# A change to a kernel

A Trainium2 kernel in raw Bass. Each change is traced through the code before it is run; then its result is given, and at the end why.

## The inputs

From the reference program:

~~~python
kernel_name = 'mk_adaln_ffn_d1_seqx_r4_ede8f9'
_drawn_inputs = setup_inputs
def setup_inputs(seed: int=0):
    np.random.seed(seed)
    _w = jnp.asarray
    def _rec_inputs():
        import jax
        import jax.numpy as jnp
        _rk = jax.random.key(seed)
        x = -0.000125 + 0.9999 * jax.random.normal(jax.random.fold_in(_rk, 1), (32, 256, 256), jnp.float32)
        _lenS = 256 - jax.random.randint(jax.random.fold_in(_rk, 7), (32,), 0, max(1, 256 // 4) + 1, jnp.int32)
        _lenS2 = 256 - jax.random.randint(jax.random.fold_in(_rk, 8), (32,), 0, max(1, 256 // 4) + 1, jnp.int32)
        cond_1024 = 0.00513981 + 1.0024 * jax.random.normal(jax.random.fold_in(_rk, 11), (32, 256), jnp.float32)
        return (x, cond_1024)
    x, cond_1024 = _rec_inputs()
    def _L0_cond_setup():
        import jax, jax.numpy as jnp
        import numpy as np
        IN_FEATURES = 256
        OUT_FEATURES = 256
        BATCH = 32
        SEQ = 256
        EPS = 1e-08
        key = jax.random.key(seed)
        k1, k2, k3 = jax.random.split(key, 3)
        Efou = jax.random.normal(k1, (BATCH, SEQ, IN_FEATURES), dtype=jnp.float32)
        y = jax.random.normal(k2, (BATCH, IN_FEATURES), dtype=jnp.float32)
        weight = jax.random.normal(k3, (IN_FEATURES, OUT_FEATURES), dtype=jnp.float32)
        return {'Efou': Efou, 'y': y, 'weight': weight}
    _L0_cond_all = _L0_cond_setup()
    _L0_cond_in = {k: v for k, v in _L0_cond_all.items() if k in ('weight',)}
    del _L0_cond_all
    def _L0_ffn_setup():
        import jax, jax.numpy as jnp
        import numpy as np
        B, S, D = (4, 512, 256)
        EXP = 4
        H = EXP * D
        E = 8
        TOP_K = 2
        key = jax.random.key(seed)
        ks = jax.random.split(key, 8)
        scale1 = 1.0 / np.sqrt(D)
        scale2 = 1.0 / np.sqrt(H)
        x = jax.random.normal(ks[0], (B, S, D), dtype=jnp.float32)
        W1 = jax.random.uniform(ks[1], (E, D, H), jnp.float32, -scale1, scale1)
        b1 = jax.random.uniform(ks[2], (E, H), jnp.float32, -scale1, scale1)
        W2 = jax.random.uniform(ks[3], (E, H, D), jnp.float32, -scale2, scale2)
        b2 = jax.random.uniform(ks[4], (E, D), jnp.float32, -scale2, scale2)
        Wr = jax.random.uniform(ks[5], (D, E), jnp.float32, -scale1, scale1)
        br = jax.random.uniform(ks[6], (E,), jnp.float32, -scale1, scale1)
        return {'input_emb': x, 'W1': W1, 'b1': b1, 'W2': W2, 'b2': b2, 'Wr': Wr, 'br': br}
    _L0_ffn_all = _L0_ffn_setup()
    _L0_ffn_in = {k: v for k, v in _L0_ffn_all.items() if k in ('W1', 'b1', 'W2', 'b2', 'Wr', 'br')}
    del _L0_ffn_all
    return {'x': x, 'cond_1024': cond_1024, 'L0_cond_weight': _L0_cond_in['weight'], 'L0_ffn_W1': _L0_ffn_in['W1'], 'L0_ffn_b1': _L0_ffn_in['b1'], 'L0_ffn_W2': _L0_ffn_in['W2'], 'L0_ffn_b2': _L0_ffn_in['b2'], 'L0_ffn_Wr': _L0_ffn_in['Wr'], 'L0_ffn_br': _L0_ffn_in['br']}
def setup_inputs(seed=0):
    import zlib
    import numpy as np
    out = dict(_drawn_inputs(seed))
    spreads = {}
    factors = {'L0_ffn_b1': 5.447, 'L0_ffn_b2': 4.419}
    for name, (base, spread) in spreads.items():
        noise = np.random.default_rng([zlib.crc32(name.encode()), seed]).standard_normal(out[name].shape)
        drawn = base * np.exp(spread * noise) if base else spread * noise
        out[name] = jnp.asarray(drawn.astype(out[name].dtype))
    for name, factor in factors.items():
        out[name] = (out[name] * factor).astype(out[name].dtype)
    return out
~~~

## The kernel

This version passes the check below. Parts that the changes do not touch are left out, as marked.

~~~python
import concourse.bass as bass
from concourse import mybir
from contextlib import ExitStack
def bass_adaln_moe_ffn(
    nc: bass.Bass,
    x: bass.AP,
    xT: bass.AP,
    condT: bass.AP,
    w: bass.AP,
    wT: bass.AP,
    wr: bass.AP,
    br: bass.AP,
    experts: bass.AP,
    b1: bass.AP,
    b2: bass.AP,
    slot_weight: bass.AP,
    out: bass.AP,
):
    f32 = mybir.dt.float32
    f32r = mybir.dt.float32r
    bf16 = mybir.dt.bfloat16
    i32 = mybir.dt.int32
    ALU = mybir.AluOpType
    ACT = mybir.ActivationFunctionType
    AX = mybir.AxisListType
    ds = bass.ds
    P = 128
    T, D = x.shape
    DC = D // P
    B = condT.shape[2]
    S = T // B
    ST = S // P
    NT = T // P
    E = br.shape[0]
    HC = b1.shape[2]
    NQ = experts.shape[1]
    CQ = HC // NQ
    QW = experts.shape[3]
    W1Q = DC * CQ * P
    TOPK = 2
    Q = (out.shape[0] - T) // P
    TB = Q * P
    UNITS = TOPK * T // P
    QB = 2
    TBT = QB * P
    NA = -(-(UNITS - 2 * E) // Q)
    LEFT = UNITS + E - 1 - Q * NA
    MAXB = NA + (LEFT + E) // QB
    NSC = Q * NA + QB * (MAXB - NA)
    MOVED = (Q - QB) * NA
    N_SPARE = -(-(NSC + Q) // Q)
    NHALF = -(-LEFT // QB)
    NJ = -(-T // TB)
    ZW = D + E
    EPS = 1e-8
    LAG = 2
    LAG_WIDE = 3
    NHP = 3
    NHX = 4
    HP = 2
    U = 8
    XG = 2
    NS = 4
    NX = 4
    NZ = 3
    NW = 4
    NXS = 6
    D_PIECES = (0, 4, 8, 16, 24, 32)
    GT = U * ST
    NG = NT // GT
    HT = NT // 2
    N_PICK = 17
    FAR = -3.0e38
    NOWHERE = 1024.0
    JW = 2 * E * 2
    TG = P // JW
    NTG = NT // TG
    HG = NTG // 2
    BG = 512 // P
    NSEG = 3 * E
    NJ1 = T // 2 // TB
    N1 = -(-(TOPK * T // 2 - E * (TB - 1)) // TB)
    NSC1 = N1 * Q
    NB_MIN = NA + -(-(UNITS - Q * NA) // QB)
    ACT_HI = (3, 6, 7)
    TAIL_HI = (3, 6, 7)
    HPT = 3
    LATE_ACT = (8, 9, 12)
    LATE_DVE = tuple(g for g in range(HG, NTG) if g not in LATE_ACT)
    HB = B // 2
    AT_RANK = HB + 3
    AT_COLUMN = HB + 12
    AT_PARTS = HB + 10
    AT_TABLE = HB + 12
    AT_WEIGHTS = HB + 13
    INIT = 8
    z_rows = nc.dram_tensor("z_rows", (T + TB, ZW), f32, kind="Internal").ap()
    d_rows = nc.dram_tensor("d_rows", (B, ZW), f32, kind="Internal").ap()
    ctx = ExitStack()
    with ctx:
        def sb(name, shape, dt, stack=ctx):
            return stack.enter_context(nc.sbuf_tensor(name, shape, dt))
        def sem(name):
            return ctx.enter_context(nc.semaphore(name))
        idx_all = sb("idx_all", [P, NSC + Q], i32)
        idx_early = sb("idx_early", [P, NSC1], i32)
        early_expert = sb("early_expert", [P, N1], i32)
        block_expert = sb("block_expert", [P, MAXB + 1], i32)
        block_segment = sb("block_segment", [P, MAXB + 1], i32)
        blocks_to = sb("blocks_to", [P, NSEG], i32)
        idx_get = sb("idx_get", [P, Q], i32)
        idx_put = sb("idx_put", [P, Q], i32)
        idx_last = sb("idx_last", [P, Q], i32)
        n_blocks = sb("n_blocks", [P, 2], i32)
        b1_all = sb("b1_all", [P, E, HC], f32)
        b2_all = sb("b2_all", [P, E, D], f32)
        ident = sb("ident", [P, P], f32)
        ident_r = sb("ident_r", [P, P], f32r)
        zero = sb("zero", [P, ZW], f32)
        start = ExitStack()
        wT_sb = sb("wT_sb", [P, DC, D], f32, start)
        w2_sb = sb("w2_sb", [P, DC, D], f32, start)
        dwr = sb("dwr", [P, 2, DC, HB, E], f32, start)
        w_sb = sb("w_sb", [P, DC, D], f32, start)
        start.close()
        raw = [sb(f"raw{k}", [P, QW], f32) for k in range(NQ)]
        early = ExitStack()
        early_row_hot = [sb(f"early_row_hot{g}", [P, TG, TOPK, P], bf16, early) for g in range(HG)]
        early.close()
        w_hi = [sb(f"w_hi{k}", [P, QW], f32r) for k in range(NQ // 2)]
        w_lo = [sb(f"w_lo{k}", [P, QW], f32r) for k in range(NQ // 2)]
        first_x = ExitStack()
        x_buf = sb("x_buf", [P, U // XG, DC, XG * S], f32, first_x)
        first_x.close()
        w_hi += [sb(f"w_hi{k}", [P, QW], f32r) for k in range(NQ // 2, NQ)]
        w_lo += [sb(f"w_lo{k}", [P, QW], f32r) for k in range(NQ // 2, NQ)]
        z_row = [sb(f"z_row{i}", [P, Q, ZW], f32) for i in range(2)]
        r_next = sb("r_next", [P, Q], f32)
        r_cur = sb("r_cur", [P, Q], f32)
        cond_sb = sb("cond_sb", [P, DC, B], f32)
        ys = sb("ys", [P, DC, B], f32)
        ys2 = sb("ys2", [P, DC, B], f32)
        wr_sb = sb("wr_sb", [P, DC, E], f32)
        v = sb("v", [P, DC, B], f32)
        root = sb("root", [P, DC, B], f32)
        tables = sb("tables", [P, 1], f32)
        rough = sb("rough", [P, DC, B], f32)
        fix = sb("fix", [P, DC, B], f32)
        dT = sb("dT", [P, DC, B], f32)
        br_rep = sb("br_rep", [P, E], f32)
        logit = sb("logit", [P, HT, E], f32)
        expo = sb("expo", [P, HT, E], f32)
        top = sb("top", [P, HT], f32)
        best = sb("best", [P, HT], f32)
        top2 = sb("top2", [P, HT], f32)
        best2 = sb("best2", [P, HT], f32)
        total2 = sb("total2", [P, HT], f32)
        inv2 = sb("inv2", [P, HT], f32)
        picks = sb("picks", [P, TOPK, NT, E], f32)
        prefer = sb("prefer", [P, E], f32)
        chosen = sb("chosen", [P, E, NT], bf16)
        before = sb("before", [P, P], bf16)
        ones_bf = sb("ones_bf", [P, P], bf16)
        ident_bf = sb("ident_bf", [P, P], bf16)
        ones = sb("ones", [P, NSEG], f32)
        carry = sb("carry", [P, E, HT], f32)
        incl = [sb(f"incl{r}", [P, E, HT], f32) for r in range(2)]
        ahead = sb("ahead", [P, E, HT], f32)
        ahead_i = sb("ahead_i", [P, E, HT], i32)
        rest_i = sb("rest_i", [P, E, HT], i32)
        col_i = sb("col_i", [P, E, NT], i32)
        mine = sb("mine", [P, TOPK, HT, E], f32)
        place = sb("place", [P, TOPK, HT], f32)
        neg_row = sb("neg_row", [P, TOPK, HT], f32)
        row = sb("row", [P, TOPK, HT], bf16)
        more = sb("more", [P, E, NJ], f32)
        count_e = sb("count_e", [P, E], f32)
        nb_e = sb("nb_e", [P, E], f32)
        full_e = sb("full_e", [P, E], f32)
        full_q = sb("full_q", [P, E], f32)
        ends = sb("ends", [P, NSEG], f32)
        full_from = sb("full_from", [P, E], f32)
        late_e = sb("late_e", [P, E], f32)
        late_end = sb("late_end", [P, E], f32)
        jump = sb("jump", [P, E], f32)
        jump_tail = sb("jump_tail", [P, E], f32)
        begin = sb("begin", [P, E], f32)
        left = sb("left", [P, E], f32)
        give = sb("give", [P, E], f32)
        given_to = sb("given_to", [P, E], f32)
        whole_q = sb("whole_q", [P, E], f32)
        short = sb("short", [P, 1], f32)
        began = sb("began", [P, NQ], f32)
        steps = sb("steps", [P, NJ], f32)
        blocks = sb("blocks", [P, MAXB + 1], f32)
        ended = sb("ended", [P, MAXB + 1], f32)
        row_no = sb("row_no", [P, 1], f32)
        iota_row = sb("iota_row", [P, P], bf16)
        iota_col = sb("iota_col", [P, NSC], f32)
        weight_j = sb("weight_j", [P, NTG], f32)
        col_j = sb("col_j", [P, NTG], f32)
        spare = sb("spare", [P, N_SPARE * Q], f32)
        free_id = sb("free_id", [P, NSC], f32)
        partial = sb("partial", [P, NTG * P], bf16)
        z_all = sb("z_all", [P, 2 * GT, ZW], f32)
        work = ExitStack()
        tie_late = sb("tie_late", [P, HT, E], f32, work)
        rest_late = sb("rest_late", [P, HT, E], f32, work)
        rank_late = sb("rank_late", [P, HT, E], f32, work)
        over_late = sb("over_late", [P, 2, TOPK, HT], f32, work)
        col_hot = sb("col_hot", [P, NTG, NSC], bf16, work)
        y_other = sb("y_other", [P, Q, D], f32, work)
        past_late = sb("past_late", [P, MAXB + 1, NSEG], f32, work)
        work.close()
        z_once = sb("z_once", [P, GT, ZW], f32)
        z_of_group = (z_all[:, GT:2 * GT, :], z_once[:], z_all[:, 0:GT, :], z_all[:, GT:2 * GT, :])
        stage_a = ExitStack()
        m_all = sb("m_all", [P, 2, DC, HB * E], f32r, stage_a)
        m_f32 = sb("m_f32", [P, DC, HB, E], f32, stage_a)
        d_sb = sb("d_sb", [B, ZW], f32, stage_a)
        d_rep = sb("d_rep", [P, 2, U, ZW], f32, stage_a)
        w_f = [sb(f"w_f{u}", [P, DC, ZW], f32, stage_a) for u in range(NW)]
        x_s = [sb(f"x_s{u}", [P, DC, S], f32, stage_a) for u in range(NS)]
        x_hi = [sb(f"x_hi{u}", [P, DC, S], f32r, stage_a) for u in range(NX)]
        x_lo = [sb(f"x_lo{u}", [P, DC, S], f32r, stage_a) for u in range(NX)]
        w_m = [sb(f"w_m{u}", [P, 2, DC, ZW], f32r, stage_a) for u in range(2)]
        stage_a.close()
        stage_b = ExitStack()
        h = [sb(f"h{i}", [P, TB], f32, stage_b) for i in range(NHP)]
        h_hi = [sb(f"h_hi{i}", [P, TB], f32r, stage_b) for i in range(NHX)]
        h_lo = [sb(f"h_lo{i}", [P, TB], f32r, stage_b) for i in range(NHX)]
        z_hi = sb("z_hi", [P, DC, TB], f32r, stage_b)
        z_lo = sb("z_lo", [P, DC, TB], f32r, stage_b)
        y = [sb("y0", [P, Q, D], f32, stage_b), y_other]
        b2_r = sb("b2_r", [P, Q, D], f32, stage_b)
        row_hot = [sb(f"row_hot{g}", [P, TG, TOPK, P], bf16, stage_b) for g in range(HG)]
        away = sb("away", [P, TG, TOPK, P], bf16, stage_b)
        hot = sb("hot", [P, TOPK, HT, 2, E, 2], bf16, stage_b)
        column = [sb(f"column{o}", [P, E, NT], f32, stage_b) for o in range(2)]
        at_first = sb("at_first", [P, E, NT], f32, stage_b)
        col_of = sb("col_of", [P, NT, 2, E, 2], bf16, stage_b)
        col_hot_early = sb("col_hot_early", [P, HG, NSC1], bf16, stage_b)
        past = sb("past", [P, N1, E], f32, stage_b)
        stage_b.close()
        in_tail = mine[:].rearrange("p k n e -> p (k n e)").rearrange("p (e n) -> p e n", e=E)
        def x_slot(j):
            if j % NXS < U // XG:
                return x_buf[:, j % NXS]
            return raw[2 + j % NXS - U // XG][:].rearrange("p (c s) -> p c s", c=DC)
        psum = ctx.enter_context(nc.psum_tensor("psum", [P, 8, 512], f32))
        bank = [psum[:, i, :] for i in range(8)]
        d_ps, dr_ps = bank[0], bank[1]
        m_ps = [bank[2 + c] for c in range(DC)]
        m_late_ps = [bank[3][:, 0:HB * E], bank[2][:, 0:HB * E]]
        z_ps = [psum[:, (4 + ST * u) % 8:(4 + ST * u) % 8 + ST, 0:ZW] for u in range(NZ)]
        def z_at(b):
            return z_ps[b % NZ if b < HB else (b + 1) % 2]
        side = bank[2]
        rank_ps = side[:, 0:E * HT].rearrange("p (e n) -> p e n", e=E)
        total_ps = side[:, E * HT:2 * E * HT].rearrange("p (e n) -> p e n", e=E)
        col_ps, table_ps = side[:, 0:NTG], side[:, NTG:NTG + NSC]
        pick_ps = bank[3].rearrange("p (k n e) -> p k n e", k=4, e=E)
        prefer_ps, bias_ps, tie_ps, rest_ps = [pick_ps[:, k] for k in range(4)]
        rank_sum_ps = bank[3][:, 0:HT * E].rearrange("p (n e) -> p n e", e=E)
        over_ps = bank[3][:, HT * E:HT * E + 2 * TOPK * HT].rearrange("p (a k n) -> p a k n", a=2, k=TOPK)
        row_ps = bank[3][:, HT * E + 2 * TOPK * HT:HT * E + 3 * TOPK * HT].rearrange("p (k n) -> p k n", k=TOPK)
        part_ps = [bank[0], bank[1], side, side]
        h_ps = [bank[i] for i in range(HPT)]
        y_ps = [bank[NHP + q] for q in range(Q)]
        zt_ps = [bank[NHP + Q + c] for c in range(DC)]
        s_in_cond = sem("s_in_cond")
        s_in_w = sem("s_in_w")
        s_in_wT = sem("s_in_wT")
        s_in_wr = sem("s_in_wr")
        s_bias = sem("s_bias")
        s_const = sem("s_const")
        s_ys = sem("s_ys")
        s_sum = sem("s_sum")
        s_v = sem("s_v")
        s_root = sem("s_root")
        s_tables = sem("s_tables")
        s_d = sem("s_d")
        s_dr = sem("s_dr")
        s_m = sem("s_m")
        s_drow = sem("s_drow")
        s_dst = sem("s_dst")
        s_drep = [sem(f"s_drep{g}") for g in range(len(D_PIECES) - 1)]
        s_w = sem("s_w")
        s_x = [sem(f"s_x{g}") for g in range(NXS)]
# ... lines 290 to 328 left out
        s_idx = sem("s_idx")
        s_raw = [sem(f"s_raw{k}") for k in range(NQ)]
        s_whi = sem("s_whi")
        s_wlo = sem("s_wlo")
# ... lines 333 to 352 left out
        N_CONST = 20
        N_FOLD = 2
        N_BIAS = 2
        N_EARLY = 2
        N_BLOCKS = 5
        def back(c, n=NHP):
            return n if c >= n else c + 1 + (HC - 1 - c) % n
        def tiles_of(b, tail):
            return QB * b + MOVED if tail else Q * b
        def by_tile(a):
            return a.rearrange("p e n -> p n e")
        def last_of(eng):
            eng.wait_ge(s_blocks, N_BLOCKS)
            return eng.value_load(n_blocks[0:1, 1:2], min_val=NB_MIN - 1 - NA, max_val=MAXB - 1 - NA) + NA
        def row_hot_at(g):
            if g < HG:
                return early_row_hot[g][:]
            return row_hot[(LATE_DVE + LATE_ACT).index(g)][:]
        def is_early(b):
            return isinstance(b, int) and b < N1
        def row_of(b):
            return z_row[b % 2] if is_early(b) else z_row[0]
        def y_at(b):
            return y[b % 2] if isinstance(b, int) and b < N1 - 1 else y[0]
        def rows_here(eng, b, tail=False):
            if tail:
                eng.wait_ge(s_get, b * (16 * QB) + 16 * (QB + MOVED + Q - QB))
            else:
                eng.wait_ge(s_get, (b + 1) * (16 * Q))
        def act_hi(b, c, tail=False):
            if tail:
                return c in TAIL_HI
            return isinstance(b, int) and b < N1 - 1 and c in ACT_HI
        def hhi_act(b, c, tail):
            if tail:
                return b * len(TAIL_HI) + (N1 - 1) * len(ACT_HI) - NA * len(TAIL_HI) + TAIL_HI.index(c) + 1
            return b * len(ACT_HI) + ACT_HI.index(c) + 1
        def expert_of(eng, b):
            if is_early(b):
                eng.wait_ge(s_early, N_EARLY)
                return eng.value_load(early_expert[0:1, b:b + 1], min_val=0, max_val=E - 1)
            if isinstance(b, int):
                eng.wait_ge(s_blocks, N_BLOCKS)
            return eng.value_load(block_expert[0:1, ds(b, 1)], min_val=0, max_val=E - 1)
        def segment_of(eng, b):
            if is_early(b):
                return eng.value_load(early_expert[0:1, b:b + 1], min_val=0, max_val=E - 1)
            return eng.value_load(block_segment[0:1, ds(b, 1)], min_val=0, max_val=NSEG - 1)
        block = ctx.enter_context(nc.Block())
        @block.sync
        def _(sp):
            sp.dma_start(w_sb[:], w.rearrange("(c p) o -> p c o", p=P)).then_inc(s_in_w, 16)
            sp.dma_start(cond_sb[:], condT).then_inc(s_in_cond, 16)
            def load_x(j):
                if j >= NXS:
                    sp.wait_ge(s_xs, (j - NXS + 1) * XG * DC)
                sp.dma_start(x_slot(j), xT[:, :, j * XG * S:(j + 1) * XG * S]).then_inc(s_x[j % NXS], 16)
            load_x(0)
            sp.dma_start(wT_sb[:], wT.rearrange("(c p) i -> p c i", p=P)).then_inc(s_in_wT, 16)
# ... lines 412 to 414 left out
            def store_z(g):
                sp.wait_ge(s_pick, (g + 1) * N_PICK)
                sp.dma_start(z_rows[ds(g * GT * P, GT * P), :].rearrange("(n p) z -> p n z", p=P),
                             z_of_group[g]).then_inc(s_zst[g], 16)
            def load_weights(e, k):
                sp.dma_start(raw[k][:], experts[e, k]).then_inc(s_raw[k], 16)
# ... lines 421 to 425 left out
            def load_d(i):
                first, end = D_PIECES[i:i + 2]
                if first >= 2 * U:
                    sp.wait_ge(s_z, first - U)
                u = first % (2 * U)
                sp.dma_start(d_rep[:, u // U, u % U:u % U + end - first].rearrange("p b z -> p (b z)"),
                             d_rows[first:end, :].rearrange("(a b) z -> a (b z)", a=1)
                             .to_broadcast([P, (end - first) * ZW])).then_inc(s_drep[i], 16)
# ... lines 434 to 456 left out
            sp.wait_ge(s_xs, B * DC)
            for k in range(2, NQ):
                load_weights(0, k)
            for q in range(Q):
                sp.dma_start(z_rows[T + q * P:T + (q + 1) * P, :], zero[:]).then_inc(s_spare, 16)
            sp.wait_ge(s_early, N_EARLY)
            for g in range(1, NSEG):
                if g == E + 1:
                    sp.wait_ge(s_blocks, N_BLOCKS)
                b = sp.value_load(blocks_to[0:1, g - 1:g], min_val=0, max_val=MAXB)
                for k in range(NQ):
                    sp.wait_ge(s_raw[k], g * 16)
                    sp.wait_ge(s_wlo, b * NQ + k + 1)
                    load_weights(g % E, k)
            for k in range(2):
                sp.wait_ge(s_init[k], INIT // 2 * 16)
            for k in range(NQ):
                sp.wait_ge(s_raw[k], NSEG * 16)
        @block.gpsimd
        def _(pool):
# ... lines 477 to 493 left out
            pool.iota(prefer[:], pattern=[[-1, E]], base=E, channel_multiplier=0, **exact).then_inc(s_const, 1)
            pool.iota(steps[:], pattern=[[TB, NJ]], base=0, channel_multiplier=0, **exact).then_inc(s_const, 1)
            pool.iota(blocks[:], pattern=[[1, MAXB + 1]], base=0, channel_multiplier=0, **exact).then_inc(s_const, 1)
            pool.iota(iota_row[:], pattern=[[1, P]], base=0, channel_multiplier=0, **exact).then_inc(s_const, 1)
# ... lines 498 to 506 left out
            def x_lo_of(b):
                pool.wait_ge(s_xhi, b + 1)
                pool.tensor_tensor(out=x_lo[b % NX][:], in0=x_s[b % NS][:], in1=x_hi[b % NX][:].bitcast(f32),
                                   op=ALU.subtract).then_inc(s_xlo, 1)
            def router_columns(b):
                if b >= 2:
                    pool.wait_ge(s_zps, b - 1)
                pool.tensor_copy(w_m[b % 2][:, :, :, D:ZW], m_all[:, :, :, b * E:(b + 1) * E]).then_inc(s_wm, 1)
            def folded_weights(b):
                if b >= HB + NW:
                    pool.wait_ge(s_zps, b - NW + 1)
                if b in D_PIECES:
                    pool.wait_ge(s_drep[D_PIECES.index(b)], 16)
                pool.tensor_tensor(out=w_f[b % NW][:, :, 0:D], in0=w_sb[:],
                                   in1=d_rep[:, b // U % 2, b % U:b % U + 1, 0:D].to_broadcast([P, DC, D]),
                                   op=ALU.mult).then_inc(s_wf, 1)
                pool.tensor_copy(w_f[b % NW][:, :, D:ZW], m_f32[:, :, b - HB, :]).then_inc(s_wf, 1)
# ... lines 524 to 535 left out
            def fetch(b, index, rows):
                for q in range(Q):
                    pool.indirect_dma_start(
                        out=row_of(b)[:, q, :], out_offset=None, in_=rows,
                        in_offset=bass.IndirectOffsetOnAxis(ap=index[:, b * Q + q:b * Q + q + 1], axis=0)
                    ).then_inc(s_get, 16)
            def rows_written():
                for g in range(2, NG):
                    pool.wait_ge(s_zst[g], 16)
            def gather(b, tail=False):
                tiles = QB if tail else Q
                pool.tensor_copy(idx_get[:, 0:tiles], idx_all[:, ds(tiles_of(b, tail), tiles)]).then_inc(s_idxg, 1)
                pool.wait_ge(s_spare, Q * 16)
                pool.wait_ge(s_idxg, b - 1)
                for q in range(tiles):
                    pool.indirect_dma_start(
                        out=z_row[0][:, q, :], out_offset=None, in_=z_rows,
                        in_offset=bass.IndirectOffsetOnAxis(ap=idx_get[:, q:q + 1], axis=0)).then_inc(s_get, 16)
            def row_free(b):
                pool.wait_ge(s_zt, b + 1)
                pool.wait_ge(s_rnext, b + 1)
            def y_ready(b, tail=False):
                pool.wait_ge(s_y, tiles_of(b + 1, tail))
                if tail:
                    pool.wait_ge(s_put, b * (16 * QB) + 16 * (Q + MOVED))
                else:
                    pool.wait_ge(s_put, (b + 1) * (16 * Q))
            def put_early(b):
                for q in range(Q):
                    pool.indirect_dma_start(
                        out=out, out_offset=bass.IndirectOffsetOnAxis(ap=idx_early[:, b * Q + q:b * Q + q + 1], axis=0),
                        in_=y_at(b)[:, q, :], in_offset=None, compute_op=ALU.add).then_inc(s_put, 16)
            def scatter_add(b, tail=False):
                tiles = QB if tail else Q
                pool.tensor_copy(idx_put[:, 0:tiles], idx_all[:, ds(tiles_of(b, tail), tiles)]).then_inc(s_idxp, 1)
                pool.wait_ge(s_init[1], INIT // 2 * 16)
                pool.wait_ge(s_idxp, b + 1)
                for q in range(tiles):
                    pool.indirect_dma_start(
                        out=out, out_offset=bass.IndirectOffsetOnAxis(ap=idx_put[:, q:q + 1], axis=0),
                        in_=y[0][:, q, :], in_offset=None, compute_op=ALU.add).then_inc(s_put, 16)
# ... lines 577 to 627 left out
        def _(act):
            act.wait_ge(s_const, 8)
            act.activation(tables[:], zero[:, 0:1], ACT.Sqrt).then_inc(s_tables, 1)
            def x_s_of(b):
                j = b // XG
                if b % XG == 0:
                    act.wait_ge(s_x[j % NXS], (j // NXS + 1) * 16)
                for c in range(DC):
                    act.activation(x_s[b % NS][:, c, :], x_slot(j)[:, c, (b % XG) * S:(b % XG + 1) * S],
                                   ACT.Copy, scale=ys[:, c, b:b + 1]).then_inc(s_xs, 1)
            def x_hi_of(b):
                act.wait_ge(s_xs, (b + 1) * DC)
                act.activation(x_hi[b % NX][:], x_s[b % NS][:], ACT.Copy).then_inc(s_xhi, 1)
            act.wait_ge(s_ys, 1)
            def z_copy(b):
                act.wait_ge(s_zps, b + 1)
                g, u = b // U, b % U
                if b == (NG - 1) * U:
                    act.wait_ge(s_zst[0], 16)
                act.activation(z_of_group[g][:, u * ST:(u + 1) * ST, :], z_at(b), ACT.Copy).then_inc(s_zcopy, 1)
            def exps(g):
                act.wait_ge(s_pick, g * N_PICK + 3)
                act.activation(expo[:, 0:GT], logit[:, 0:GT], ACT.Exp).then_inc(s_exp, 1)
# ... lines 651 to 666 left out
            def aways(n, r, g, half):
                if half == 0 and n >= 1:
                    act.wait_ge(s_rowhot2, n)
                for t in range(half * TG // 2, (half + 1) * TG // 2):
                    for k in range(TOPK):
                        act.activation(away[:, t, k, :], iota_row[:], ACT.Abs,
                                       bias=neg_row[:, k, (g - r * HG) * TG + t:(g - r * HG) * TG + t + 1]
                                       ).then_inc(s_away, 1)
            def row_hot_of(n):
                act.wait_ge(s_part, HG)
                act.wait_ge(s_away, (n + 1) * TG * TOPK)
                act.activation(row_hot_at(LATE_ACT[n]), away[:], ACT.Relu, bias=ones[:, 0:1],
                               scale=-1.0).then_inc(s_rowhot2, 1)
            def hot_scaled(r, k):
                act.wait_ge(s_hot, 2 * (r + 1))
                act.activation(hot[:, k, :, 1], hot[:, k, :, 0], ACT.Copy, scale=row_no[:, 0:1]).then_inc(s_hot2, 1)
            def partial_of(g):
                act.wait_ge(s_part, (g // BG + 1) * BG)
                act.activation(partial[:, g * P:(g + 1) * P], part_ps[g // BG][:, (g % BG) * P:(g % BG + 1) * P],
                               ACT.Copy, scale=weight_j[:, g:g + 1]).then_inc(s_psb, 1)
            def col_of_of(r, o, a):
                act.wait_ge(s_column, 2 * r + o + 1)
                tiles = slice(0, NT if r else HT)
                act.activation(col_of[:, tiles, a, :, o], by_tile(column[o][:, :, tiles]), ACT.Copy,
                               bias=float(o)).then_inc(s_colof, 1)
            def weights_hi(b, k, seg, fresh):
                act.wait_ge(s_raw[k], seg * 16 + 16)
                if not fresh:
                    act.wait_ge(s_h2, (b - 1) * HC + (k + 1) * CQ)
                act.activation(w_hi[k][:], raw[k][:], ACT.Copy).then_inc(s_whi, 1)
            def z_hi_of(b, fresh, width=TB):
                act.wait_ge(s_zt, b + 1)
                if not fresh:
                    act.wait_ge(s_h1, b * HC)
                for c in range(DC):
                    act.activation(z_hi[:, c, 0:width], zt_ps[c][:, 0:width], ACT.Copy).then_inc(s_zhi, 1)
            def copy_x(i):
                rows = T // INIT
                act.dma_start(out[ds(i * rows, rows), :], x[ds(i * rows, rows), :]).then_inc(s_init[i * 2 // INIT], 16)
            def second_half(b, c):
# ... lines 707 to 739 left out
                if b in (8, 9) and c in (0, 2):
                    g = HG + (b - 8) * BG + c
                    partial_of(g)
                    partial_of(g + 1)
# ... lines 744 to 748 left out
            def block_of_act(b, fresh, tail=False, final=False):
                wide = tail or is_early(b)
                width, n_h = (TBT, HPT) if tail else (TB, HP)
                e = expert_of(act, b)
                seg = segment_of(act, b)
                if not final:
                    seg_next = segment_of(act, b + 1)
                for c in range(HC):
                    act.wait_ge(s_h1, b * HC + c + 1)
                    if not (fresh and c < NHP):
                        act.wait_ge(s_hlo, b * HC + c + 1 - back(c))
                    if act_hi(b, c, tail):
                        act.wait_ge(s_h2, b * HC + c + 1 - NHX)
                        act.activation(h_hi[c % NHX][:, 0:width], h_ps[c % n_h][:, 0:width], ACT.Relu,
                                       bias=b1_all[:, ds(e, 1), c]).then_inc(s_hhi_act, 1)
                    act.activation(h[c % NHP][:, 0:width], h_ps[c % n_h][:, 0:width], ACT.Relu,
                                   bias=b1_all[:, ds(e, 1), c]).then_inc(s_relu, 1)
                    if c == 0:
                        weights_hi(b, 2, seg, fresh)
                    if c == 1:
                        act.wait_ge(s_rcur, b + 1)
                        for q in range(QB if tail else Q):
                            act.activation(b2_r[:, q, :], b2_all[:, ds(e, 1), :].rearrange("p a d -> p (a d)"),
                                           ACT.Copy, scale=r_cur[:, q:q + 1]).then_inc(s_b2r, 1)
                    if c == 2:
# ... lines 774 to 788 left out
            for b in range(HB, B):
                z_copy(b)
                if b == AT_WEIGHTS:
                    act.wait_ge(s_part, HG)
                    expert_of(act, 0)
                    seg_first = segment_of(act, 0)
                    weights_hi(0, 0, seg_first, True)
                    weights_hi(0, 1, seg_first, True)
                if b == AT_COLUMN:
                    for g in range(HG):
                        partial_of(g)
                    for a in range(2):
# ... lines 801 to 818 left out
        def _(dve):
            done = {}
            def step(ins, s):
                done[s.name] = done.get(s.name, 0) + 1
                ins.then_inc(s, 1)
                dve.wait_ge(s, done[s.name])
# ... lines 825 to 829 left out
            def w_m_lo(u):
                for c in range(DC):
                    dve.tensor_tensor(out=w_m[u][:, 1, c, 0:D], in0=w_sb[:, c, :],
                                      in1=w_m[u][:, 0, c, 0:D].bitcast(f32), op=ALU.subtract).then_inc(s_w, 1)
# ... lines 834 to 847 left out
            def router_factors(n):
                some = slice(n * HB, (n + 1) * HB)
                dve.tensor_tensor(out=dwr[:, n], in0=dT[:, :, some].unsqueeze(3).to_broadcast([P, DC, HB, E]),
                                  in1=wr_sb[:].unsqueeze(2).to_broadcast([P, DC, HB, E]), op=ALU.mult).then_inc(s_d, 1)
# ... lines 852 to 866 left out
            def late_columns():
                dve.wait_ge(s_m, 2)
                for c in range(DC):
                    dve.tensor_copy(m_f32[:, c].rearrange("p b e -> p (b e)"), m_late_ps[c]).then_inc(s_mf32, 1)
                dve.wait_ge(s_mf32, DC)
                dve.tensor_copy(prefer_ps, prefer[:].unsqueeze(1).to_broadcast([P, GT, E])).then_inc(s_pickc, 1)
                dve.wait_ge(s_bias, 2 * 16)
                dve.tensor_copy(bias_ps, br_rep[:].unsqueeze(1).to_broadcast([P, GT, E])).then_inc(s_pickc, 1)
            def z_of(b):
                dve.wait_ge(s_zps, b + 1)
                g, u = b // U, b % U
                if b in D_PIECES:
                    dve.wait_ge(s_drep[D_PIECES.index(b)], 16)
                dve.tensor_tensor(out=z_of_group[g][:, u * ST:(u + 1) * ST, :], in0=z_at(b),
                                  in1=d_rep[:, g % 2, u:u + 1, :].to_broadcast([P, ST, ZW]), op=ALU.mult).then_inc(s_z, 1)
# ... lines 882 to 895 left out
                def over_e(a):
                    return a[:, 0:width].unsqueeze(2).to_broadcast([P, width, E])
# ... lines 898 to 947 left out
            PICK = ((1, 2), (3, 4), (5, 6), (7, 8), (9, 10), (11, 12), (13, 14), (15, 16, 17))
            def last(s):
                dve.wait_ge(s, done[s.name])
            def signal(ins, s):
                done[s.name] = done.get(s.name, 0) + 1
                ins.then_inc(s, 1)
            def by_expert(a, n):
                return a.unsqueeze(2).to_broadcast([P, E, n])
            def position(n, r):
# ... lines 957 to 976 left out
                if n == 6:
                    signal(dve.tensor_tensor(out=mine[:], in0=picks[:, :, half, :],
                                             in1=rank_sum.unsqueeze(1).to_broadcast([P, TOPK, HT, E]), op=ALU.mult), s_place)
                if n == 7:
                    signal(dve.tensor_reduce(place[:], mine[:], AX.X, ALU.add), s_place)
# ... lines 982 to 990 left out
                if n in (10, 11):
                    if r:
                        dve.wait_ge(s_part, HG)
                    o = 11 - n
                    dve.tensor_tensor(out=hot[:, :, :, 0, :, o], in0=picks[:, :, half, :],
                                      in1=over[:, 1 - o].unsqueeze(3).to_broadcast([P, TOPK, HT, E]),
                                      op=ALU.mult).then_inc(s_hot, 1)
                if n == 12:
                    signal(dve.tensor_single_scalar(col_i[:, :, half], ahead_i[:], P.bit_length() - 1,
                                                    op=ALU.logical_shift_right), s_place)
            def row_hot_of(r, g):
                if r:
                    dve.wait_ge(s_part, HG)
                t = (g - r * HG) * TG
                dve.tensor_tensor(out=row_hot_at(g).rearrange("p t k r -> p k t r"),
                                  in0=iota_row[:].unsqueeze(1).unsqueeze(1).to_broadcast([P, TOPK, TG, P]),
                                  in1=(row[:] if r else row_ps)[:, :, t:t + TG].unsqueeze(3).to_broadcast([P, TOPK, TG, P]),
                                  op=ALU.is_equal).then_inc(s_rowhot, 1)
            def full_blocks():
                c1 = incl[0][:, :, HT - 1]
                signal(dve.tensor_tensor(out=more[:, :, 0:NJ1], in0=by_expert(c1, NJ1),
                                         in1=steps[:, 1:NJ1 + 1].unsqueeze(1).to_broadcast([P, E, NJ1]), op=ALU.is_ge), s_block)
                last(s_block)
                signal(dve.tensor_reduce(full_e[:], more[:, :, 0:NJ1], AX.X, ALU.add), s_block)
                last(s_block)
                signal(dve.tensor_tensor_scan(ends[:, 0:E], ones[:, 0:E], full_e[:], 0.0, ALU.mult, ALU.add), s_block)
                dve.tensor_scalar(full_q[:], full_e[:], float(Q), None, ALU.mult).then_inc(s_dec, 1)
                last(s_block)
                signal(dve.tensor_tensor(out=full_from[:], in0=ends[:, 0:E], in1=full_e[:], op=ALU.subtract), s_block)
            def early_tables():
                last(s_block)
                signal(dve.tensor_tensor(out=past[:], in0=blocks[:, 0:N1].unsqueeze(2).to_broadcast([P, N1, E]),
                                         in1=ends[:, 0:E].unsqueeze(1).to_broadcast([P, N1, E]), op=ALU.is_ge), s_block)
                dve.tensor_copy(blocks_to[:, 0:E], ends[:, 0:E]).then_inc(s_early, 1)
                last(s_block)
                signal(dve.tensor_reduce(ended[:, 0:N1], past[:], AX.X, ALU.add), s_block)
                for k in range(NQ):
                    dve.memset(began[:, k:k + 1], 0.0).then_inc(s_wlo, 1)
                last(s_block)
                dve.tensor_copy(early_expert[:], ended[:, 0:N1]).then_inc(s_early, 1)
            def first_column(r):
                tiles = slice(0, NT if r else HT)
                n = NT if r else HT
                last(s_block)
                last(s_place)
                signal(dve.scalar_tensor_tensor(out=at_first[:, :, tiles], in0=by_expert(full_from[:], n), scalar=float(Q),
                                                in1=col_i[:, :, tiles], op0=ALU.mult, op1=ALU.add), s_block)
            def beyond(r, o):
                tiles = slice(0, NT if r else HT)
                n = NT if r else HT
                if r:
                    dve.wait_ge(s_colof, 4)
                dve.wait_ge(s_dec, 1)
                signal(dve.scalar_tensor_tensor(out=column[o][:, :, tiles], in0=col_i[:, :, tiles], scalar=float(o),
                                                in1=by_expert(full_q[:], n), op0=ALU.add, op1=ALU.is_ge), s_block)
            def early_column(o):
                last(s_block)
                dve.scalar_tensor_tensor(out=column[o][:, :, 0:HT], in0=column[o][:, :, 0:HT], scalar=NOWHERE,
                                         in1=at_first[:, :, 0:HT], op0=ALU.mult, op1=ALU.add).then_inc(s_column, 1)
            def late_jump(o):
                last(s_block)
                signal(dve.tensor_tensor(out=column[o][:], in0=column[o][:], in1=by_expert(jump[:], NT), op=ALU.mult), s_block)
            def from_first(o):
                last(s_block)
                signal(dve.tensor_tensor(out=column[o][:], in0=column[o][:], in1=at_first[:], op=ALU.add), s_block)
            def in_tails(o):
                signal(dve.scalar_tensor_tensor(out=in_tail, in0=col_i[:], scalar=float(o), in1=by_expert(whole_q[:], NT),
                                                op0=ALU.add, op1=ALU.is_ge), s_block)
            def tail_jump(o):
                last(s_block)
                signal(dve.tensor_tensor(out=in_tail, in0=in_tail, in1=by_expert(jump_tail[:], NT), op=ALU.mult), s_block)
            def late_column(o):
                last(s_block)
                dve.tensor_tensor(out=column[o][:], in0=column[o][:], in1=in_tail, op=ALU.add).then_inc(s_column, 1)
# ... lines 1065 to 1078 left out
            dve.wait_ge(s_hot, 2)
            for k in range(TOPK):
                dve.tensor_scalar(hot[:, k, :, 1], hot[:, k, :, 0], row_no[:, 0:1], None, ALU.mult).then_inc(s_hot2, 1)
            last(s_place)
            for g in range(HG):
                row_hot_of(0, g)
            full_blocks()
# ... lines 1086 to 1092 left out
            dve.wait_ge(s_colps, 1)
            step(dve.tensor_copy(col_j[:, 0:HG], col_ps[:, 0:HG]), s_colj)
            dve.tensor_tensor(out=col_hot_early[:], in0=iota_col[:, 0:NSC1].unsqueeze(1).to_broadcast([P, HG, NSC1]),
                              in1=col_j[:, 0:HG].unsqueeze(2).to_broadcast([P, HG, NSC1]),
                              op=ALU.is_equal).then_inc(s_colhot, 1)
            dve.wait_ge(s_tab, 1)
            dve.tensor_scalar(idx_early[:], table_ps[:, 0:NSC1], -1.0, None, ALU.add).then_inc(s_idx_early, 1)
            early_tables()
            def second_half(n):
# ... lines 1102 to 1138 left out
                if n == 36:
                    last(s_block)
                    dve.tensor_tensor(out=late_e[:], in0=nb_e[:], in1=full_e[:], op=ALU.subtract).then_inc(s_block, 1)
                    signal(dve.scalar_tensor_tensor(out=left[:], in0=nb_e[:], scalar=-float(TB), in1=count_e[:],
                                                    op0=ALU.mult, op1=ALU.add), s_block)
                    done[s_block.name] += 1
# ... lines 1145 to 1173 left out
                if n == 39:
# ... lines 1175 to 1181 left out
                    dve.tensor_tensor(out=jump[:], in0=ends[:, E - 1:2 * E - 1], in1=ends[:, 0:E],
                                      op=ALU.subtract).then_inc(s_block, 1)
                    signal(dve.scalar_tensor_tensor(out=left[:], in0=late_e[:], scalar=-float(TB), in1=count_e[:],
                                                    op0=ALU.mult, op1=ALU.add), s_block)
                    done[s_block.name] += 2
# ... lines 1187 to 1256 left out
            TURN = {2: (1, 2), 4: (3,), 5: (4, 5)}
            def weights_lo(b, k):
                dve.wait_ge(s_whi, b * NQ + k + 1)
                dve.tensor_tensor(out=w_lo[k][:], in0=raw[k][:], in1=w_hi[k][:].bitcast(f32),
                                  op=ALU.subtract).then_inc(s_wlo, 1)
            def z_lo_of(b, width=TB):
                for c in range(DC):
                    dve.wait_ge(s_zhi, b * DC + c + 1)
                    dve.tensor_tensor(out=z_lo[:, c, 0:width], in0=zt_ps[c][:, 0:width], in1=z_hi[:, c, 0:width].bitcast(f32),
                                      op=ALU.subtract).then_inc(s_zlo, 1)
            def take_weights(b, fresh, tail=False):
                tiles = QB if tail else Q
                e = expert_of(dve, b)
                rows_here(dve, b, tail)
                if not fresh:
                    dve.wait_ge(s_rcur, b)
                dve.tensor_copy(r_next[:, 0:tiles],
                                row_of(b)[:, 0:tiles, ds(e + D, 1)].rearrange("p q a -> p (q a)")).then_inc(s_rnext, 1)
            def y_of(b, counted=s_y, tail=False):
# ... lines 1276 to 1281 left out
                for q in range(tiles):
# ... lines 1283 to 1286 left out
                    dve.scalar_tensor_tensor(out=y_at(b)[:, q, :], in0=y_ps[q][:, 0:D], scalar=r_cur[:, q:q + 1],
                                             in1=b2_r[:, q, :], op0=ALU.mult, op1=ALU.add).then_inc(counted, 1)
            def weights_of_block(b, fresh, tail=False):
                dve.wait_ge(s_rnext, b + 1)
                if not fresh:
                    dve.wait_ge(s_y, tiles_of(b, tail))
                dve.tensor_copy(r_cur[:], r_next[:]).then_inc(s_rcur, 1)
            def block_of_dve(b, fresh, tail=False, final=False):
                width = TBT if tail else TB
                wide = tail or is_early(b)
                after_tail = tail and not isinstance(b, int)
# ... lines 1298 to 1304 left out
                for c in range(HC):
                    i = c % NHX
                    dve.wait_ge(s_relu, b * HC + c + 1)
                    if not (fresh and c < NHX):
                        dve.wait_ge(s_h2, b * HC + c + 1 - NHX)
                    if act_hi(b, c, tail):
                        dve.wait_ge(s_hhi_act, hhi_act(b, c, tail))
                        given += 1
                    else:
                        dve.tensor_copy(h_hi[i][:, 0:width], h[c % NHP][:, 0:width]).then_inc(s_hhi, 1 + given)
                        given = 0
                        dve.wait_ge(s_hhi, b * HC + c + 1)
                    dve.tensor_tensor(out=h_lo[i][:, 0:width], in0=h[c % NHP][:, 0:width], in1=h_hi[i][:, 0:width].bitcast(f32),
                                      op=ALU.subtract).then_inc(s_hlo, 1)
                    if c == (0 if tail else 1):
# ... lines 1320 to 1353 left out
        def _(pe):
# ... lines 1355 to 1366 left out
            def router_products(n, into):
                for ic in range(DC):
                    for c in range(DC):
                        ins = pe.matmul(into[ic][:, 0:HB * E], wT_sb[:, c, ic * P:(ic + 1) * P],
                                        dwr[:, n, c, :, :].rearrange("p b e -> p (b e)"), start=(c == 0), stop=(c == DC - 1))
                ins.then_inc(s_m, 1)
            pe.wait_ge(s_in_wT, 16)
            router_products(0, m_ps)
            def project_plain(b):
                pe.wait_ge(s_xs, (b + 1) * DC)
                pe.wait_ge(s_wf, (b - HB + 1) * N_FOLD)
                if b < HB + 2:
                    pe.wait_ge(s_z, (b - HB) * 2 + HB - 2)
                else:
                    pe.wait_ge(s_zcopy, b - HB - 1)
                for j in range(ST):
                    for c in range(DC):
                        ins = pe.matmul(z_at(b)[:, j, :], x_s[b % NS][:, c, j * P:(j + 1) * P], w_f[b % NW][:, c, :],
                                        start=(c == 0), stop=(c == DC - 1))
                ins.then_inc(s_zps, 1)
# ... lines 1387 to 1402 left out
            def ranks(r):
                half = chosen[:, :, r * HT:(r + 1) * HT]
                pe.wait_ge(s_chosen, r + 2)
                pe.matmul(rank_ps, before[:], half, start=True, stop=True).then_inc(s_rank, 1)
                pe.matmul(total_ps, ones_bf[:], half, start=True, stop=True).then_inc(s_rank, 1)
# ... lines 1408 to 1413 left out
            def parts(r, g):
                if g in LATE_ACT:
                    pe.wait_ge(s_rowhot2, LATE_ACT.index(g) + 1)
                else:
                    pe.wait_ge(s_rowhot, (tuple(range(HG)) + LATE_DVE).index(g) + 1)
                rows = row_hot_at(g)
                if g >= HG + BG:
                    pe.wait_ge(s_psb, HG + BG)
                for t in range(TG):
                    for k in range(TOPK):
                        ins = pe.matmul(part_ps[g // BG][t * JW:(t + 1) * JW, (g % BG) * P:(g % BG + 1) * P],
                                        hot[:, k, (g - r * HG) * TG + t].rearrange("p s e o -> p (s e o)"),
                                        rows[:, t, k, :], start=(k == 0), stop=(k == TOPK - 1))
                ins.then_inc(s_part, 1)
            def columns(r):
                pe.wait_ge(s_colof, 4 * (r + 1))
                for g in range(NTG if r else HG):
                    ins = pe.matmul(col_ps[:, g:g + 1],
                                    col_of[:, g * TG:(g + 1) * TG].rearrange("p t s e o -> p (t s e o)"),
                                    ident_bf[:, 0:1], start=True, stop=True)
                ins.then_inc(s_colps, 1)
            def table(r):
                groups, width = (NTG, NSC) if r else (HG, NSC1)
                pe.wait_ge(s_colhot, 1 + 4 * r)
                for g in range(groups):
                    pe.wait_ge(s_psb, g + 1)
                    ins = pe.matmul(table_ps[:, 0:width], partial[:, g * P:(g + 1) * P], (col_hot if r else col_hot_early)[:, g, :],
                                    start=(g == 0), stop=(g == groups - 1))
                ins.then_inc(s_tab, 1)
            for b in range(HB, B):
# ... lines 1444 to 1446 left out
                if b == AT_PARTS:
                    pe.wait_ge(s_hot2, TOPK)
                    for g in range(BG):
                        parts(0, g)
# ... lines 1451 to 1455 left out
            def second_half(b, c):
                if (b, c) == (3, 1):
                    ranks(1)
                if (b, c) == (7, 6):
                    pe.wait_ge(s_hot2, 2 * TOPK)
                    for g in range(HG, HG + BG):
                        parts(1, g)
# ... lines 1463 to 1470 left out
            def transpose_z(b, tail=False):
                rows_here(pe, b, tail)
                for c in range(DC):
                    for q in range(QB if tail else Q):
                        ins = pe.transpose(zt_ps[c][:, q * P:(q + 1) * P].bitcast(f32r),
                                           row_of(b)[:, q, c * P:(c + 1) * P].bitcast(f32r), ident_r[:])
                ins.then_inc(s_zt, 1)
            def w1(part, c, dc):
                o = dc * CQ * P + (c % CQ) * P
                return part[c // CQ][:, o:o + P]
            def w2(part, c):
                o = W1Q + (c % CQ) * D
                return part[c // CQ][:, o:o + D]
            def first_product(b, c, fresh, tail):
                width, n_h = (TBT, HPT) if tail else (TB, HP)
                if c % CQ == 0:
                    pe.wait_ge(s_wlo, (b + 1) * NQ + c // CQ + 1)
                if not (fresh and c < HP):
                    pe.wait_ge(s_relu, b * HC + c + 1 - (back(c, HPT) if tail else HP))
# ... lines 1490 to 1514 left out
            def block_of_pe(b, fresh, tail=False, final=False):
                lag = LAG_WIDE if tail or is_early(b) else LAG
                for c in range(HC):
                    if c == (4 if fresh else 4 if tail else 2) and not final:
                        transpose_z(b + 1, tail)
                    first_product(b, c, fresh, tail)
                    if c >= lag:
                        second_product(b, c - lag, fresh, tail)
                    if is_early(b):
                        second_half(b, c)
                for c in range(HC - lag, HC):
                    second_product(b, c, fresh, tail)
# ... lines 1527 to 1536 left out
def kernel(**inputs):
# ... lines 1538 to 1541 left out
    P = 128
    Q = 3
    a = {k: _np.asarray(v) for k, v in inputs.items()}
    x = a["x"]
    B, S, D = x.shape
    w = a["L0_cond_weight"]
    W1, W2 = a["L0_ffn_W1"], a["L0_ffn_W2"]
    E, _, H = W1.shape
    HC, DC, NQ = H // P, D // P, 4
# ... lines 1551 to 1564 left out
    NT = B * S // P
    JW = 4 * E
# ... lines 1567 to 1571 left out
    args = [nc.dram_tensor(k, v.shape, _mybir.dt.from_np(v.dtype), kind="ExternalInput").ap()
            for k, v in arrays.items()]
    out = nc.dram_tensor("out", (B * S + Q * P, D), _mybir.dt.from_np(x.dtype), kind="ExternalOutput").ap()
# ... lines 1575 to 1578 left out
~~~

## The check

Each version is built for the chip and then run in the instruction-level simulator with its race detector on. The run must end, and the outputs must be finite and agree with the reference within bounds. A version can fail by a data race, a semaphore race, a deadlock, NaN or inf, wrong values, a read of memory that it has not written, or a refusal by the build. The simulator fills memory that was never written with NaN and refuses most reads of bytes that still belong to an earlier tile. The race detector takes semaphore waits and drains, with what follows from them, as order. Queue order serves between TensorE's matmuls and transposes, except in the row-tile case below; on another engine it does not order a compute instruction's write after an earlier compute instruction's read, whatever the distance. It also counts as data races, when nothing orders them, two engines on one PSUM bank and 32-partition quadrant, reads included; two matmuls from different row tiles of one tiling mode into one bank and quadrant; and two Pool instructions in which different Q7 cores both read or both write the same 16 partitions, the cores being counted from each operand's start partition. A wait on an engine's compute instruction covers its earlier compute instructions. Most reads of SBUF or PSUM bytes last written under another tensor's name are refused, padding included.

## Change 1, to the kernel above

~~~diff
--- before.py
+++ after.py
@@ -129,11 +129,6 @@
         early.close()
         w_hi = [sb(f"w_hi{k}", [P, QW], f32r) for k in range(NQ // 2)]
         w_lo = [sb(f"w_lo{k}", [P, QW], f32r) for k in range(NQ // 2)]
-        first_x = ExitStack()
-        x_buf = sb("x_buf", [P, U // XG, DC, XG * S], f32, first_x)
-        first_x.close()
-        w_hi += [sb(f"w_hi{k}", [P, QW], f32r) for k in range(NQ // 2, NQ)]
-        w_lo += [sb(f"w_lo{k}", [P, QW], f32r) for k in range(NQ // 2, NQ)]
         z_row = [sb(f"z_row{i}", [P, Q, ZW], f32) for i in range(2)]
         r_next = sb("r_next", [P, Q], f32)
         r_cur = sb("r_cur", [P, Q], f32)
@@ -219,6 +214,7 @@
         m_f32 = sb("m_f32", [P, DC, HB, E], f32, stage_a)
         d_sb = sb("d_sb", [B, ZW], f32, stage_a)
         d_rep = sb("d_rep", [P, 2, U, ZW], f32, stage_a)
+        x_buf = sb("x_buf", [P, U // XG, DC, XG * S], f32, stage_a)
         w_f = [sb(f"w_f{u}", [P, DC, ZW], f32, stage_a) for u in range(NW)]
         x_s = [sb(f"x_s{u}", [P, DC, S], f32, stage_a) for u in range(NS)]
         x_hi = [sb(f"x_hi{u}", [P, DC, S], f32r, stage_a) for u in range(NX)]
@@ -226,11 +222,8 @@
         w_m = [sb(f"w_m{u}", [P, 2, DC, ZW], f32r, stage_a) for u in range(2)]
         stage_a.close()
         stage_b = ExitStack()
-        h = [sb(f"h{i}", [P, TB], f32, stage_b) for i in range(NHP)]
-        h_hi = [sb(f"h_hi{i}", [P, TB], f32r, stage_b) for i in range(NHX)]
-        h_lo = [sb(f"h_lo{i}", [P, TB], f32r, stage_b) for i in range(NHX)]
-        z_hi = sb("z_hi", [P, DC, TB], f32r, stage_b)
-        z_lo = sb("z_lo", [P, DC, TB], f32r, stage_b)
+        w_hi += [sb(f"w_hi{k}", [P, QW], f32r, stage_b) for k in range(NQ // 2, NQ)]
+        w_lo += [sb(f"w_lo{k}", [P, QW], f32r, stage_b) for k in range(NQ // 2, NQ)]
         y = [sb("y0", [P, Q, D], f32, stage_b), y_other]
         b2_r = sb("b2_r", [P, Q, D], f32, stage_b)
         row_hot = [sb(f"row_hot{g}", [P, TG, TOPK, P], bf16, stage_b) for g in range(HG)]
@@ -241,6 +234,11 @@
         col_of = sb("col_of", [P, NT, 2, E, 2], bf16, stage_b)
         col_hot_early = sb("col_hot_early", [P, HG, NSC1], bf16, stage_b)
         past = sb("past", [P, N1, E], f32, stage_b)
+        h = [sb(f"h{i}", [P, TB], f32, stage_b) for i in range(NHP)]
+        h_hi = [sb(f"h_hi{i}", [P, TB], f32r, stage_b) for i in range(NHX)]
+        h_lo = [sb(f"h_lo{i}", [P, TB], f32r, stage_b) for i in range(NHX)]
+        z_hi = sb("z_hi", [P, DC, TB], f32r, stage_b)
+        z_lo = sb("z_lo", [P, DC, TB], f32r, stage_b)
         stage_b.close()
         in_tail = mine[:].rearrange("p k n e -> p (k n e)").rearrange("p (e n) -> p e n", e=E)
         def x_slot(j):
~~~

### Trace

1. The hunks in order.
   - Hunk 1 drops the `first_x` region (`x_buf` overlaid by `w_hi[2..3]`, `w_lo[2..3]`).
   - Hunk 2 puts `x_buf` into `stage_a`, between `d_rep` and `w_f`.
   - Hunk 3 removes `h`, `h_hi`, `h_lo`, `z_hi`, `z_lo` from the head of `stage_b` and puts `w_hi[2..3]`, `w_lo[2..3]` there.
   - Hunk 4 places the removed five at the end of `stage_b`.
   - No instruction, semaphore, wait or PSUM bank changes. Only SBUF addresses move.

2. Constants: D=256, DC=2, B=32, HB=16, S=256, E=8, ZW=264, TB=384, NQ=4, QW=1024, HG=8, NT=64, HT=32, N1=14, NSC1=42. `x_buf` is 4·2·512·4 = 16384 B, and each of the four moved weight buffers is 4096 B, also 16384 in all.

3. Does space still fit? Old `stage_b`: 23040 (h to z_lo) + 3072 + 3072 + 16384 + 2048 + 4096 + 4096 + 2048 + 4096 + 672 + 448 = 63072. New: 63072 + 16384 = 79456. New `stage_a`: 62496 + 16384 = 78880. The permanent part shrinks by 16384, so the peak is unchanged. Space is no issue.

4. New `stage_a` offsets from the common base:
   - `m_all` 0, `m_f32` 2048, `d_sb` 3072, `d_rep` 4128 to 21024.
   - `x_buf` 21024 to 37408.
   - `w_f0` 37408, `w_f1` 39520, `w_f2` 41632, `w_f3` 43744 to 45856.
   - `x_s` 45856 to 54048 (2048 each).
   - `x_hi` to 62240, `x_lo` to 70432, `w_m` to 78880.

5. New `stage_b` offsets:
   - `w_hi2`, `w_hi3` 0 to 8192; `w_lo2`, `w_lo3` to 16384.
   - `y0` to 19456, `b2_r` to 22528, `row_hot` to 38912, `away` to 40960.
   - `hot` 40960 to 45056.
   - `column` 45056 to 49152, `at_first` to 51200, `col_of` to 55296.
   - `col_hot_early` to 55968, `past` to 56416, then `h` through `z_lo` to 79456.

6. For comparison, the old offsets had `w_f` at 21024 to 29472 and `x_s` at 29472 to 37664, while `hot` lay at 47616 to 51712 and `column` onward above it. Those later buffers, up to `col_of`, fell on `x_lo` and `w_m`, whose users are the split projections. The old `hot` therefore missed both `w_f` and `x_s`.

7. Are `w_f` and `x_s` dead when `hot` is written now? PE runs `for b in range(HB, B)`, and `project_plain(b)` reads `x_s[b % NS]` and `w_f[b % NW]` for b = 16 to 31. Within that same loop, at `b == AT_PARTS` = 26, PE executes `pe.wait_ge(s_hot2, TOPK)` and then `parts(0, g)`, reading `hot`. DVE writes both halves of `hot` before that: `dve.tensor_scalar(hot[:, k, :, 1], ...).then_inc(s_hot2, 1)`. Batches 27 to 31 still have to be projected, so the lifetimes overlap.

8. Overlaid bytes: `hot` 40960 to 45056 covers the end of `w_f1`, all of `w_f2` and most of `w_f3`. Pool writes `w_f[b % 4][:, :, 0:D]` after only `pool.wait_ge(s_zps, b - NW + 1)`. For b=31 that is s_zps >= 28, slot 3, bytes 43744 onward. For b=27, also slot 3, it is s_zps >= 24. Neither `folded_weights` nor the `hot` writer names the other's semaphore: the printed `hot` writes increment `s_hot` or `s_hot2`, and Pool waits on `s_zps` and `s_drep`. DVE sees `s_zps` through `z_of`, which covers only the split projections, and Pool may be up to four batches ahead of PE. The write for b=27 is unordered against DVE.

9. Could an omitted wait in `position` close it? Exact issue positions are left out. Even so, contents cannot coexist: the values of `hot` must last through the later `parts(0, g)` while `w_f` is refilled for 27 to 31. An unseen wait cannot repair that without delaying a buffer that PE consumes inside the same loop.

10. The same holds for the others. At AT_COLUMN = 28, ACT performs `col_of_of`, which reads from `column`; the two `column` buffers (45056 to 49152) lie on `w_f3`, `x_s0` and `x_s1`. `col_of` lies on `x_s2` and `x_s3`. ACT writes `x_s` under `x_s_of` with no wait on `s_column`, and DVE writes `column` with no wait on `s_xs`. More unordered pairs result.

11. The remaining overlays: `w_hi[2]` falls on `m_all`, `m_f32` and `d_sb`, and is written inside `block_of_act`, after ACT's last z_copy. `h` to `z_lo` fall on `x_hi`, `x_lo`, `w_m`, which serve the first half. Those look quiet. `early_row_hot` still matches `w_hi[0..1]`, `w_lo[0..1]` at 16384 B.

12. Ranking: clobbered `w_f`/`hot` bytes would also lead to a read of bytes last written under another name. The overwriting access itself comes earlier than such a read, and it is unordered against Pool's run-ahead `w_f` writes or PE's reads. The forecast is a data race on `hot` against `w_f`, with a refused foreign-name read as the nearest alternative.

Verdict before the run: it fails with a data race (chance of passing: 3 in 100).

### Result

The version read memory that it had not written, or went out of bounds.

~~~text
RuntimeError: Attempt to read data for sbuf tensor w_f2 (id: 127) accessed memory that's potentially conflicting with
  - hot (line 102, 
~~~

## Trying a fix

Step 8 found it: `hot` at 40960 to 45056 covers all of `w_f2`, the tensor whose read was refused. The message, cut after "line 102,", names `hot` as the other owner. The same shift put `column` and `col_of` on `x_s` (step 10), so order must be mended for all.

~~~diff
--- before.py
+++ after.py
@@ -225,4 +225,9 @@
         w_hi += [sb(f"w_hi{k}", [P, QW], f32r, stage_b) for k in range(NQ // 2, NQ)]
         w_lo += [sb(f"w_lo{k}", [P, QW], f32r, stage_b) for k in range(NQ // 2, NQ)]
+        h = [sb(f"h{i}", [P, TB], f32, stage_b) for i in range(NHP)]
+        h_hi = [sb(f"h_hi{i}", [P, TB], f32r, stage_b) for i in range(NHX)]
+        h_lo = [sb(f"h_lo{i}", [P, TB], f32r, stage_b) for i in range(NHX)]
+        z_hi = sb("z_hi", [P, DC, TB], f32r, stage_b)
+        z_lo = sb("z_lo", [P, DC, TB], f32r, stage_b)
         y = [sb("y0", [P, Q, D], f32, stage_b), y_other]
         b2_r = sb("b2_r", [P, Q, D], f32, stage_b)
@@ -235,9 +240,4 @@
         col_hot_early = sb("col_hot_early", [P, HG, NSC1], bf16, stage_b)
         past = sb("past", [P, N1, E], f32, stage_b)
-        h = [sb(f"h{i}", [P, TB], f32, stage_b) for i in range(NHP)]
-        h_hi = [sb(f"h_hi{i}", [P, TB], f32r, stage_b) for i in range(NHX)]
-        h_lo = [sb(f"h_lo{i}", [P, TB], f32r, stage_b) for i in range(NHX)]
-        z_hi = sb("z_hi", [P, DC, TB], f32r, stage_b)
-        z_lo = sb("z_lo", [P, DC, TB], f32r, stage_b)
         stage_b.close()
         in_tail = mine[:].rearrange("p k n e -> p (k n e)").rearrange("p (e n) -> p e n", e=E)
~~~

`hot` moves to 64000, over `x_lo` and `w_m`; from `y0` on, every buffer regains its old overlap with `w_f` and later buffers, since both sides shift by 16384. The total stays 79456. New overlaps put the late weights on `m_all` to `d_rep`, and `h` to `z_hi` on `d_rep` and `x_buf`. Their printed first writes follow the last projection, which waits on `s_xs` and `s_wf`. A left-out earlier write is the remaining risk. Chance of passing: 90 in 100.

The patched version passed the check.

The run confirms the reordering (no chip run) but tests no hunk alone. It cures the fault: `w_f` and `hot` no longer share bytes. It gives up the five buffers' place at the end; `x_buf` and the late weights stay moved. "over `x_lo` and `w_m`" is false for `hot`: 64000 to 68096 lies on `x_lo` only; `column` reaches `w_m`. The forecast omits `z_lo`, on `x_buf` and `w_f0`.

## Why change 1 failed

The deciding rule is the check's: most reads of SBUF or PSUM bytes last written under another tensor's name are refused, that of `w_f2` among them. Before the change `hot` lay on `x_lo`, which `project_plain` never reads, so its loop to b = 31 could run beside `hot`.

A chip would be harmed too (not run): by the code's layout, the projection would multiply by selection data, or `parts` by weights.

The trace in hindsight. Steps 4 to 9 found the pair, but step 12 ranked it wrongly: "The overwriting access itself comes earlier than such a read". It assumed that the race report comes first. Step 9 already said "contents cannot coexist": ordering the accesses does not by itself keep both. Unless one write is held back until the other content has been read for the last time, either `w_f2` or `hot` is lost before its reader, so with the accesses ordered the refused read is the failure to expect. The race rested on step 8's missing waits, with `position`'s issue places partly left out. Whether a race would also be reported was not shown.

Step 10 inferred unordered `x_s` pairs from missing waits alone. ACT does wait on `s_column` in `col_of_of`, but only after its last writes of `x_s0` and `x_s1`, so that wait does not order the `column` pairs. It also omitted that `at_first`, 49152 to 51200, lies on `x_s1` and `x_s2`, and that `col_of`, 51200 to 55296, reaches `x_hi0`. The overlap of `column` and `col_of` with `x_s` is real, and the patched version lacks it. Step 11 omitted that `w_hi[3]` and the two `w_lo` also lie on `d_rep`, an overlap that the patched version keeps. Its list of remaining overlays also left out `y0`, `b2_r`, `row_hot` and `away`, which lie on `d_rep`, `x_buf`, `w_f0` and `w_f1`; in the patched version these four lie from the end of `w_f0` to the start of `x_lo`, as in the original kernel.

To carry over. When overlaid SBUF regions are reordered, recompute every offset and compare lifetimes of each overlapping pair. If both contents must be live at once, expect a read under the wrong name even where waits order the accesses, and rank it above a race that depends on unseen order.
